# A change to a kernel

A Trainium2 kernel in Tile for eight cores. Each change is traced through the code before it is run; then its result is given, and at the end why.

## The reference

~~~python
import numpy as np
import jax
import jax.numpy as jnp
def _softmax(x, axis=-1):
    return jax.nn.softmax(x, axis=axis)
def _gelu(x):
    return jax.nn.gelu(x, approximate=True)
def _silu(x):
    return jax.nn.silu(x)
def _sigmoid(x):
    return jax.nn.sigmoid(x)
def _layernorm(x, axis=-1, eps=1e-05):
    m = jnp.mean(x, axis=axis, keepdims=True)
    v = jnp.var(x, axis=axis, keepdims=True)
    return (x - m) / jnp.sqrt(v + eps)
def _scatter_add(tgt, idx, src, axis=0):
    return tgt.at[idx].add(src)
def _segment_sum(src, seg, n):
    return jax.ops.segment_sum(src, seg, n)
kernel_name = 'mk_adj_resnorm_d1_adj_r2_546442'
def setup_float32(seed: int=0):
    np.random.seed(seed)
    _w = jnp.asarray
    def _rec_inputs():
        import jax
        import jax.numpy as jnp
        _gk = jax.random.key(0)
        x = 7.22e-05 + 1 * jax.random.normal(jax.random.fold_in(_gk, 1), (16, 512, 256), jnp.float32)
        _w = (1.0 + jnp.arange(512, dtype=jnp.float32)) ** (-0.5)
        _w = _w / _w.mean()
        _pij = jnp.clip(0.0078125 * _w[:, None] * _w[None, :], 0.0, 1.0)
        _a = jax.random.uniform(jax.random.fold_in(_gk, 2), (512, 512)) < _pij
        _a = jnp.logical_or(_a, jnp.swapaxes(_a, -1, -2))
        _a = jnp.logical_or(_a, jnp.eye(512, dtype=bool))
        _af = _a.astype(jnp.float32)
        _af = _af * jax.random.uniform(jax.random.fold_in(_gk, 3), (512, 512), jnp.float32, 0.05, 0.00390622)
        adj = _af
        return (x, adj)
    x, adj = _rec_inputs()
    def _L0_gnn_setup():
        import jax, jax.numpy as jnp
        import numpy as np
        B, N, D, T = (64, 128, 256, 3)
        def _lin(v, W, b):
            return jnp.einsum('...i,oi->...o', v, W) + b
        key = jax.random.key(0)
        ks = jax.random.split(key, 12)
        s2 = 1.0 / np.sqrt(2 * D)
        s1 = 1.0 / np.sqrt(D)
        return {'x': jax.random.normal(ks[0], (B, N, D), jnp.float32), 'in_mat': jax.random.uniform(ks[1], (N, N), jnp.float32) / N, 'out_mat': jax.random.uniform(ks[2], (N, N), jnp.float32) / N, 'w3_w': jax.random.normal(ks[3], (D, 2 * D), jnp.float32) * s2, 'w3_b': jnp.zeros((D,), jnp.float32), 'u3_w': jax.random.normal(ks[4], (D, D), jnp.float32) * s1, 'u3_b': jnp.zeros((D,), jnp.float32), 'w4_w': jax.random.normal(ks[5], (D, 2 * D), jnp.float32) * s2, 'w4_b': jnp.zeros((D,), jnp.float32), 'w5_w': jax.random.normal(ks[6], (D, 2 * D), jnp.float32) * s2, 'w5_b': jnp.zeros((D,), jnp.float32), 'u5_w': jax.random.normal(ks[7], (D, D), jnp.float32) * s1, 'u5_b': jnp.zeros((D,), jnp.float32)}
    _L0_gnn_all = _L0_gnn_setup()
    _L0_gnn_in = {k: v for k, v in _L0_gnn_all.items() if k in ('w3_w', 'w3_b', 'u3_w', 'u3_b', 'w4_w', 'w4_b', 'w5_w', 'w5_b', 'u5_w', 'u5_b')}
    del _L0_gnn_all
    return {'x': x, 'adj': adj, 'L0_gnn_w3_w': _L0_gnn_in['w3_w'], 'L0_gnn_w3_b': _L0_gnn_in['w3_b'], 'L0_gnn_u3_w': _L0_gnn_in['u3_w'], 'L0_gnn_u3_b': _L0_gnn_in['u3_b'], 'L0_gnn_w4_w': _L0_gnn_in['w4_w'], 'L0_gnn_w4_b': _L0_gnn_in['w4_b'], 'L0_gnn_w5_w': _L0_gnn_in['w5_w'], 'L0_gnn_w5_b': _L0_gnn_in['w5_b'], 'L0_gnn_u5_w': _L0_gnn_in['u5_w'], 'L0_gnn_u5_b': _L0_gnn_in['u5_b']}
def reference_float32(x, adj, L0_gnn_w3_w, L0_gnn_w3_b, L0_gnn_u3_w, L0_gnn_u3_b, L0_gnn_w4_w, L0_gnn_w4_b, L0_gnn_w5_w, L0_gnn_w5_b, L0_gnn_u5_w, L0_gnn_u5_b):
    import jax
    import jax.numpy as jnp
    def _L0_gnn_ref(x, in_mat, out_mat, w3_w, w3_b, u3_w, u3_b, w4_w, w4_b, w5_w, w5_b, u5_w, u5_b):
        import jax, jax.numpy as jnp
        import numpy as np
        B, N, D, T = (64, 128, 256, 3)
        def _lin(v, W, b):
            return jnp.einsum('...i,oi->...o', v, W) + b
        h = x
        for _ in range(T):
            a_in = jnp.einsum('nm,bmd->bnd', in_mat, h)
            a_out = jnp.einsum('nm,bmd->bnd', out_mat, h)
            av = jnp.concatenate([a_in, a_out], axis=-1)
            z = jax.nn.sigmoid(_lin(av, w3_w, w3_b) + _lin(h, u3_w, u3_b))
            r = jax.nn.sigmoid(_lin(av, w4_w, w4_b) + _lin(h, u3_w, u3_b))
            hv = jnp.tanh(_lin(av, w5_w, w5_b) + _lin(r * h, u5_w, u5_b))
            h = (1.0 - z) * h + z * hv
        return h
    x = _layernorm(x + _L0_gnn_ref(x, adj, adj, L0_gnn_w3_w, L0_gnn_w3_b, L0_gnn_u3_w, L0_gnn_u3_b, L0_gnn_w4_w, L0_gnn_w4_b, L0_gnn_w5_w, L0_gnn_w5_b, L0_gnn_u5_w, L0_gnn_u5_b), axis=-1)
    return x
_drawn_inputs = setup_float32
def setup_float32(seed=0):
    import zlib
    import numpy as np
    out = dict(_drawn_inputs(seed))
    spreads = {'L0_gnn_w3_b': (0.0, 0.46),
     'L0_gnn_u3_b': (0.0, 0.406),
     'L0_gnn_w4_b': (0.0, 0.8),
     'L0_gnn_w5_b': (0.0, 0.1),
     'L0_gnn_u5_b': (0.0, 0.1)}
    factors = {'L0_gnn_w3_w': 2.889, 'L0_gnn_w4_w': 7.03}
    for name, (base, spread) in spreads.items():
        noise = np.random.default_rng([zlib.crc32(name.encode()), seed]).standard_normal(out[name].shape)
        drawn = base * np.exp(spread * noise) if base else spread * noise
        out[name] = jnp.asarray(drawn.astype(out[name].dtype))
    for name, factor in factors.items():
        out[name] = (out[name] * factor).astype(out[name].dtype)
    return out
def setup_inputs():
    return {k: jnp.asarray(v).astype(jnp.bfloat16) for k, v in setup_float32(0).items()}
def reference(**inputs):
    out = reference_float32(**{k: v.astype(jnp.float32) for k, v in inputs.items()})
    return jax.tree.map(lambda v: v.astype(jnp.bfloat16), out)
~~~

## The kernel

This version passes the check below.

~~~python
from concourse import bass, mybir
from concourse.masks import make_identity
from concourse.replica_groups import get_cc_xor_peer_info
BF = mybir.dt.bfloat16
F32 = mybir.dt.float32
I32 = mybir.dt.int32
ACT = mybir.ActivationFunctionType
ALU = mybir.AluOpType
EPS = 1e-5
T = 3
GROUPS = [list(range(8))]
PIECES = [(b, t) for b in range(2) for t in range(4)]
NEAR_FAR = (2, 3, 4, 5, 6, 7)
ARRIVALS = [(ci, lo, hi) for ci in range(8) for lo, hi in ([(1, 3), (4, 7)] if ci in NEAR_FAR else [(1, 7)])]
def input_shard_spec():
    return {"x": (("core_a", "core_b", "hbm"), None, None)}
def kernel(tc, ins, outs):
    nc = tc.nc
    out = outs[0]
    x, adj = ins["x"], ins["adj"]
    with (
        tc.sbuf_pool(name="c", bufs=1) as c,
        tc.sbuf_pool(name="w", bufs=2) as w,
        tc.sbuf_pool(name="s", bufs=4) as s,
        tc.psum_pool(name="pa", bufs=2) as pa,
        tc.psum_pool(name="pr", bufs=2) as pr,
        tc.psum_pool(name="pv", bufs=2) as pv,
        tc.psum_pool(name="pt", bufs=2) as pt,
        tc.manual_schedule(engines={mybir.EngineType.PE, mybir.EngineType.DVE, mybir.EngineType.Activation, mybir.EngineType.Pool}),
    ):
        xt = [c.tile([128, 4, 256], BF, name=f"x{b}") for b in range(2)]
        xv = [x[b].rearrange("(t p) d -> p t d", t=4) for b in range(2)]
        adj_sb = c.tile([128, 4, 512], BF, name="adj_sb")
        adjv = adj.rearrange("(t p) m -> p t m", t=4)
        adjT = c.tile([128, 4, 512], BF, name="adjT")
        xT = [c.tile([128, 2, 512], BF, name=f"xT{b}") for b in range(2)]
        rawT = {n: c.tile([128, 4, 256], BF, name=f"raw_{n}") for n in ("w4", "w5")}
        raw_w3 = c.tile([128, 2, 512], BF, name="raw_w3")
        WT = {n: c.tile([128, 2, 256], BF, name=f"{n}T") for n in ("u3", "w4", "w5", "d", "u5")}
        def wT(dst, n):
            nc.sync.dma_start_transpose(out=dst[:], in_=ins[f"L0_gnn_{n}_w"][:, :])
        nc.sync.dma_start(out=adj_sb[:, 0:1, :], in_=adjv[:, 0:1, :])
        nc.scalar.dma_start(out=adj_sb[:, 1:2, :], in_=adjv[:, 1:2, :])
        nc.sync.dma_start(out=adj_sb[:, 2:3, :], in_=adjv[:, 2:3, :])
        nc.scalar.dma_start(out=adj_sb[:, 3:4, :], in_=adjv[:, 3:4, :])
        dummy = c.tile([128, 512], BF, name="dummy")
        nc.vector.memset(dummy[:], 0.0)
        warm = s.tile([128, 1], F32, name="warm")
        nc.scalar.activation(warm[:], dummy[:, 0:1], ACT.Sigmoid)
        nc.sync.dma_start(out=xt[0][:], in_=xv[0])
        nc.sync.dma_start_transpose(out=xT[0][:], in_=x[0, :, :])
        wT(WT["u3"], "u3")
        wT(rawT["w4"], "w4")
        wT(rawT["w5"], "w5")
        wT(WT["u5"], "u5")
        nc.sync.dma_start(out=xt[1][:], in_=xv[1])
        nc.sync.dma_start_transpose(out=xT[1][:], in_=x[1, :, :])
        ident = c.tile([128, 128], BF, name="ident")
        make_identity(nc, ident[:])
        brows = c.tile([128, 128], BF, name="brows")
        nc.gpsimd.memset(brows[:], 0.0)
        for i, n in enumerate(("w3", "u3", "w4", "w5", "u5")):
            nc.gpsimd.dma_start(out=brows[2 * i:2 * i + 2, :], in_=ins[f"L0_gnn_{n}_b"].rearrange("(o p) -> o p", p=128))
        nc.gpsimd.dma_start(out=raw_w3[:], in_=ins["L0_gnn_w3_w"].rearrange("(o p) k -> p o k", p=128))
        nident = c.tile([128, 128], BF, name="nident")
        nc.gpsimd.tensor_scalar(nident[:], ident[:], -1.0, None, ALU.mult)
        zero = c.tile([128, 1], F32, name="zero")
        nc.gpsimd.memset(zero[:], 0.0)
        mhalf = c.tile([128, 2], F32, name="mhalf")
        nc.gpsimd.memset(mhalf[:], -0.5)
        bias = c.tile([128, 3, 2], F32, name="bias")
        bcol = c.tile([128, 5, 2], F32, name="bcol")
        def bias_cols():
            ps = pt.tile([128, 128], BF, name="ps_t")
            nc.tensor.transpose(ps[:], brows[:], ident[:])
            nc.vector.tensor_copy(bcol[:], ps[:, 0:10].rearrange("p (i o) -> p i o", o=2))
            for i, (a, b) in enumerate(((0, 1), (2, 1), (3, 4))):
                nc.gpsimd.tensor_add(bias[:, i, :], bcol[:, a, :], bcol[:, b, :])
        brow = c.tile([128, 256], BF, name="brow")
        nc.gpsimd.memset(brow[:], 0.0)
        for i, n in enumerate(("w5", "u5")):
            nc.sync.dma_start(out=brow[i:i + 1, :], in_=ins[f"L0_gnn_{n}_b"].rearrange("(a d) -> a d", a=1))
        ones = c.tile([128, 128], BF, name="ones")
        nc.gpsimd.memset(ones[:], 1.0)
        recv = [c.tile([128, 8, 256], BF, name=f"recv{i}") for i in range(len(PIECES))]
        ybf = [t[:, 0, :] for t in recv]
        stats9 = [c.tile([128, 9], F32, name=f"stats{i}") for i in range(len(PIECES))]
        for n in (512, 512, 512, 512, 256):
            ps = pv.tile([128, n], F32, name="ps_v")
            nc.tensor.matmul(ps[:], dummy[:, 0:128], dummy[:, 0:n], start=True, stop=True)
        def evac(o, i, eng):
            if eng == "v":
                nc.vector.tensor_copy(o, i)
            else:
                nc.scalar.copy(o, i)
        for t in range(4):
            ps = (pt if t % 2 else pa).tile([128, 4, 128], BF, name="ps_t" if t % 2 else "ps_a")
            for k in range(4):
                nc.tensor.transpose(ps[:, k, :], adj_sb[:, t, k * 128:(k + 1) * 128], ident[:])
            evac(adjT[:, :, t * 128:(t + 1) * 128], ps[:], "vavv"[t])
        s_w3 = c.tile([128, 2, 256], BF, name="s_w3")
        hT = [xT[0], xT[1]]
        htok = [xt[0], xt[1]]
        def mm(ps, W, src, o, start=False, stop=False):
            for k in range(2):
                nc.tensor.matmul(ps[:], W[:, k, o * 128:(o + 1) * 128], src[k], start=start and k == 0, stop=stop and k == 1, skip_group_check=True)
        class Step:
            def __init__(self, b, cols):
                self.b, self.cols = b, cols
                self.n = n = cols.stop - cols.start
                self.h = [hT[b][:, k, cols] for k in range(2)]
                self.aT = w.tile([128, 2, n], BF, name=f"aT_{n}")
                self.r = w.tile([128, 2, n], BF, name=f"r_{n}")
                self.z = w.tile([128, 2, n], BF, name=f"z_{n}")
                self.v = w.tile([128, 2, n], BF, name=f"v_{n}")
                self.rh = w.tile([128, 2, n], BF, name=f"rh_{n}")
                self.new = w.tile([128, 2, n], BF, name=f"new{b}_{n}")
            def agg(self, d, width=512):
                ps = pa.tile([128, self.n], F32, name="ps_a")
                for j in range(0, 512, width):
                    for k in range(4):
                        nc.tensor.matmul(ps[:, j:j + width], htok[self.b][:, k, d * 128:(d + 1) * 128], adjT[:, k, j:j + width], start=j == k == 0, stop=k == 3, skip_group_check=True)
                evac(self.aT[:, d, :], ps[:], "a")
            def hu(self):
                self.a = [self.aT[:, k, :] for k in range(2)]
                self.R = [pr.tile([128, self.n], F32, name="ps_r") for _ in range(2)]
                for o in range(2):
                    mm(self.R[o], WT["u3"], self.h, o, start=True)
            def w4(self):
                for o in range(2):
                    mm(self.R[o], WT["w4"], self.a, o, stop=True)
                    nc.scalar.activation(self.r[:, o, :], self.R[o][:], ACT.Sigmoid, bias=bias[:, 1, o:o + 1])
            def reset(self):
                for o in range(2):
                    nc.vector.tensor_mul(self.rh[:, o, :], self.r[:, o, :], self.h[o])
            def gate_r(self):
                self.w4()
                self.reset()
            def gate_v(self):
                self.V = [pv.tile([128, self.n], F32, name="ps_v") for _ in range(2)]
                for o in range(2):
                    mm(self.V[o], WT["w5"], self.a, o, start=True)
            def gate_z(self):
                for o in range(2):
                    mm(self.R[o], WT["d"], self.a, o, stop=True)
                    nc.scalar.activation(self.z[:, o, :], self.R[o][:], ACT.Sigmoid, bias=bias[:, 0, o:o + 1])
                nc.vector.tensor_mul(self.r[:], self.z[:], hT[self.b][:, :, self.cols])
                nc.vector.tensor_sub(self.r[:], hT[self.b][:, :, self.cols], self.r[:])
            def cand(self):
                for o in range(2):
                    mm(self.V[o], WT["u5"], [self.rh[:, k, :] for k in range(2)], o, stop=True)
                    nc.scalar.activation(self.v[:, o, :], self.V[o][:], ACT.Tanh, bias=bias[:, 2, o:o + 1])
            def zv(self, o):
                nc.vector.tensor_mul(self.v[:, o, :], self.v[:, o, :], self.z[:, o, :])
            def state(self, o):
                nc.vector.tensor_add(self.new[:, o, :], self.v[:, o, :], self.r[:, o, :])
            def out_v(self):
                self.cand()
                for o in range(2):
                    self.zv(o)
                    self.state(o)
            def to_tok(self):
                ht = w.tile([128, 4, 256], BF, name=f"htok{self.b}")
                for o in range(2):
                    nc.sync.dma_start_transpose(out=ht[:, :, o * 128:(o + 1) * 128], in_=self.new[:, o, :])
                return ht
        class Norm:
            def tok(self, t, src, I=None, start=False, stop=False):
                for o in range(2):
                    nc.tensor.matmul(self.Y[t][:, o * 128:(o + 1) * 128], src[:, o, t * 128:(t + 1) * 128], (I or ident)[:], start=start and o == 0, stop=stop, skip_group_check=True)
            def stats(self, t):
                self.st[t] = stats9[self.ci + t]
                nc.vector.bn_stats(self.st[t][:, 0:6], self.Y[t])
            def aggr(self, t):
                nc.vector.bn_aggr(self.mv[:, t, :], self.st[t][:])
            def rstd(self, t):
                nc.gpsimd.tensor_tensor(self.rs[:, t:t + 1], self.mv[:, t, 1:2], mhalf[:, 0:1], ALU.pow)
            def sd(self, t):
                nc.scalar.activation(self.rs[:, t:t + 1], self.mv[:, t, 1:2], ACT.Sqrt, bias=zero[:])
            def inv(self, t):
                nc.vector.reciprocal(self.rs[:, t:t + 1], self.rs[:, t:t + 1])
            def neg(self, t):
                self.nm = s.tile([128, 1], F32, name="nm")
                nc.vector.scalar_tensor_tensor(self.nm[:], self.mv[:, t, 0:1], -1.0, self.rs[:, t:t + 1], ALU.mult, ALU.mult)
            def apply(self, t, engine):
                mv, rs, y, ps = self.mv[:, t, 0:1], self.rs[:, t:t + 1], ybf[self.ci + t], self.Y[t]
                if engine == "a":
                    nc.scalar.activation(y, ps, ACT.Identity, bias=self.nm[:], scale=rs)
                else:
                    nc.vector.tensor_scalar(y, ps, mv, rs, ALU.subtract, ALU.mult)
            def center(self, t):
                nc.vector.tensor_scalar(ybf[self.ci + t], self.Y[t], self.mv[:, t, 0:1], None, ALU.subtract)
            def scale(self, t):
                nc.vector.tensor_scalar(ybf[self.ci + t], ybf[self.ci + t], self.rs[:, t:t + 1], None, ALU.mult)
        class Last(Norm):
            def __init__(self, b, t0, nt, hx):
                self.b, self.nt, self.n = b, nt, nt * 128
                self.cols = slice(t0 * 128, (t0 + nt) * 128)
                self.ci = b * 4 + t0
                self.h = [hT[b][:, k, self.cols] for k in range(2)]
                self.hf = hT[b][:, :, self.cols]
                self.hx = hx
                for n in ("l_a", "l_r", "l_z", "l_v", "l_rh", "l_p"):
                    setattr(self, n[2:], w.tile([128, 2, self.n], BF, name=f"{n}{self.n}"))
                self.V, self.st, self.Y = [None] * 2, [None] * 2, [None] * 2
                self.mv = s.tile([128, 2, 2], F32, name="mv")
                self.rs = s.tile([128, 2], F32, name="rs")
            def agg(self, engines):
                if self.nt == 2:
                    P = [pa.tile([128, 256], F32, name="ps_a")[:] for _ in range(2)]
                else:
                    A = pa.tile([128, 2, 128], F32, name="ps_a")
                    P = [A[:, d, :] for d in range(2)]
                for d in range(2):
                    for k in range(4):
                        nc.tensor.matmul(P[d], htok[self.b][:, k, d * 128:(d + 1) * 128], adjT[:, k, self.cols], start=k == 0 and (self.nt == 2 or d == 0), stop=k == 3, skip_group_check=True)
                    if self.nt == 2:
                        evac(self.a[:, d, :], P[d], engines[d])
                if self.nt == 1:
                    evac(self.a[:], A[:], engines)
            def front(self):
                if self.nt == 2:
                    self.R = [pr.tile([128, 256], F32, name="ps_r")[:] for _ in range(2)]
                else:
                    R = pr.tile([128, 2, 128], F32, name="ps_r")
                    self.R = [R[:, o, :] for o in range(2)]
                for o in range(2):
                    for k in range(2):
                        nc.tensor.matmul(self.R[o], WT["u3"][:, k, o * 128:(o + 1) * 128], self.h[k], start=k == 0 and (self.nt == 2 or o == 0), stop=False, skip_group_check=True)
            def gate(self, os, W, dst, bi):
                for o in os:
                    for k in range(2):
                        nc.tensor.matmul(self.R[o], WT[W][:, k, o * 128:(o + 1) * 128], self.a[:, k, :], start=False, stop=k == 1, skip_group_check=True)
                for o in os:
                    nc.scalar.activation(dst[:, o, :], self.R[o], ACT.Sigmoid, bias=bias[:, bi, o:o + 1])
            def gate_r(self):
                for os in ([0], [1]) if self.nt == 2 else ([0, 1],):
                    self.gate(os, "w4", self.r, 1)
            def gate_z(self, *os):
                self.gate(os, "d", self.z, 0)
            def rhm(self, sl=slice(0, 2)):
                nc.vector.tensor_mul(self.rh[:, sl, :], self.r[:, sl, :], self.hf[:, sl, :])
            def gate_v(self, o):
                if o == 0:
                    self.V = pv.tile([128, 2, 256], F32, name="ps_v")
                mm(self.V[:, o, :], WT["w5"], [self.a[:, k, :] for k in range(2)], o, start=o == 0)
            def out_k(self, k):
                for o in range(2):
                    nc.tensor.matmul(self.V[:, o, :], WT["u5"][:, k, o * 128:(o + 1) * 128], self.rh[:, k, :], start=False, stop=k == 1, skip_group_check=True)
            def tanh(self):
                for o in range(2):
                    nc.scalar.activation(self.v[:, o, :], self.V[:, o, :], ACT.Tanh, bias=bias[:, 2, o:o + 1])
            def zv(self):
                nc.vector.tensor_sub(self.p[:], self.v[:], self.hf)
                nc.vector.tensor_mul(self.v[:], self.p[:], self.z[:])
            def residual(self):
                nc.vector.tensor_add(self.v[:], self.v[:], self.hx)
            def gate_vt(self, i):
                sl = slice(i * 128, i * 128 + 128)
                V = pv.tile([128, 2, 128], F32, name="ps_v")
                for o in range(2):
                    mm(V[:, o, :], WT["w5"], [self.a[:, k, sl] for k in range(2)], o, start=o == 0)
                    nc.tensor.matmul(V[:, o, :], brow[:, o * 128:(o + 1) * 128], ones[:], start=False, stop=False, skip_group_check=True)
                self.V[i] = V
            def out_vt(self, i):
                sl = slice(i * 128, i * 128 + 128)
                for o in range(2):
                    mm(self.V[i][:, o, :], WT["u5"], [self.rh[:, k, sl] for k in range(2)], o, stop=True)
                nc.scalar.activation(self.v[:, :, sl], self.V[i][:], ACT.Tanh)
            def zh(self):
                nc.vector.tensor_mul(self.p[:], self.z[:], self.hf)
            def hx_zh(self):
                nc.vector.tensor_sub(self.hx, self.hx, self.p[:])
            def zvt(self, i):
                sl = slice(i * 128, i * 128 + 128)
                nc.vector.tensor_mul(self.v[:, :, sl], self.v[:, :, sl], self.z[:, :, sl])
            def tok_s(self, t):
                self.Y[t] = pt.tile([128, 256], F32, name="ps_t")[:]
                self.tok(t, self.v, start=True, stop=True)
            def tok_x(self, t):
                pool, name = (pt, "ps_t") if self.nt == 2 else (pa, "ps_a")
                self.Y[t] = pool.tile([128, 256], F32, name=name)[:]
                self.tok(t, self.hx, start=True)
        def h_plus_x(b, t0, eng):
            hx = c.tile([128, 2, 256], BF, name=f"hx{b}{t0}")
            cols = slice(t0 * 128, t0 * 128 + 256)
            eng.tensor_add(hx[:], hT[b][:, :, cols], xT[b][:, :, cols])
            return hx
        def halves_sum(n):
            for o in range(2):
                sl = slice(o * 128, (o + 1) * 128)
                nc.vector.tensor_add(WT[n][:, :, sl], rawT[n][:, 0:2, sl], rawT[n][:, 2:4, sl])
        full = slice(0, 512)
        A = Step(0, full)
        A.agg(0, 128)
        bias_cols()
        A.agg(1)
        A.hu()
        nc.vector.tensor_add(s_w3[:], raw_w3[:, :, 0:256], raw_w3[:, :, 256:512])
        ps = pt.tile([128, 2, 256], BF, name="ps_t")
        for k in range(2):
            for o in range(2):
                nc.tensor.transpose(ps[:, k, o * 128:(o + 1) * 128], s_w3[:, o, k * 128:(k + 1) * 128], ident[:])
        halves_sum("w4")
        A.w4()
        halves_sum("w5")
        nc.vector.tensor_sub(WT["d"][:], ps[:], WT["w4"][:])
        A.reset()
        A.gate_v()
        A.gate_z()
        A.out_v()
        seq = [(1, i, full, None) for i in range(1)]
        for i in range(1, T - 1):
            seq += [(0, i, full, None), (1, i, full, None)]
        def finish(st):
            htok[st.b] = st.to_tok()
            hT[st.b] = st.new
        finish(A)
        for t in stats9:
            nc.gpsimd.memset(t[:, 6:8], 0.0)
            nc.gpsimd.memset(t[:, 8:9], 256 * EPS)
        for b, i, cols, _ in seq:
            S = Step(b, cols)
            S.agg(0)
            S.agg(1)
            S.hu()
            S.gate_r()
            S.gate_v()
            S.gate_z()
            if (b, i) != (1, T - 2):
                S.out_v()
                finish(S)
                if (b, i) == (0, T - 2):
                    hx00, hx02 = (h_plus_x(0, t0, nc.gpsimd) for t0 in (0, 2))
        S.cand()
        C0 = Last(0, 0, 2, hx00[:])
        C0.agg("aa")
        C0.front()
        C0.gate_r()
        S.zv(0)
        S.state(0)
        S.zv(1)
        C0.rhm(slice(0, 1))
        S.state(1)
        C0.rhm(slice(1, 2))
        finish(S)
        hx10 = h_plus_x(1, 0, nc.gpsimd)
        with tc.collective(replica_groups=GROUPS, shared_outs=[t[:, 1:8] for t in recv], sems=len(ARRIVALS)) as cc:
            ov = out.rearrange("(r b) (t p) d -> b t p r d", b=2, t=4)
            def send(*cis):
                for arm in tc.SwitchCoreId([mybir.EngineType.Pool]):
                    rank = arm.logical % 8
                    if rank:
                        peer = get_cc_xor_peer_info(arm.logical, rank, node_id_4=arm.node_id_4)
                        for ci in cis:
                            g = next(i for i, (cj, lo, hi) in enumerate(ARRIVALS) if cj == ci and lo <= rank <= hi)
                            cc.remote_dma(recv[ci][:, rank], ybf[ci], remote_sem=cc.sems[g], pid=peer.peer_pid, routing_id=peer.peer_routing_id, dma_engine_mask=peer.peer_dma_mask)
                    elif 0 in cis:
                        cc.wait_entry_barrier(synchronizes=[t[:, 1:8] for t in recv])
            def store(*cis):
                for arm in tc.SwitchCoreId([mybir.EngineType.Pool, mybir.EngineType.SP]):
                    if arm.logical % 8:
                        continue
                    inc = [bin(get_cc_xor_peer_info(arm.logical + r, r, node_id_4=arm.node_id_4).peer_dma_mask).count("1") if r else 0 for r in range(8)]
                    for i, (ci, lo, hi) in enumerate(ARRIVALS):
                        if ci not in cis:
                            continue
                        b, t = PIECES[ci]
                        cc.wait_inc(cc.sems[i], sum(inc[lo:hi + 1]), acquire=[recv[ci][:, lo:hi + 1]])
                        lo = lo if lo > 1 else 0
                        nc.sync.dma_start(out=ov[b, t, :, lo:hi + 1, :], in_=recv[ci][:, lo:hi + 1])
            C1, C2 = Last(0, 2, 2, hx02[:]), Last(1, 0, 2, hx10[:])
            def new_v(L, P=None):
                L.gate_v(0)
                L.gate_v(1)
                if P:
                    P.tok_s(0)
                    P.tok_s(1)
                L.gate_z(0)
                L.out_k(0)
                L.gate_z(1)
                L.out_k(1)
                L.tanh()
            hx12 = h_plus_x(1, 2, nc.vector)
            new_v(C0)
            C1.agg("va")
            C1.front()
            C0.zv()
            C0.residual()
            C1.gate_r()
            C1.rhm(slice(0, 1))
            C1.rhm(slice(1, 2))
            new_v(C1, C0)
            C0.stats(0)
            C0.aggr(0)
            C0.rstd(0)
            C0.stats(1)
            C0.aggr(1)
            C0.rstd(1)
            C0.apply(0, "v")
            C2.agg("va")
            C0.neg(1)
            C0.apply(1, "a")
            send(0)
            send(1)
            store(0, 1)
            C2.front()
            C1.zv()
            C1.tok_x(0)
            C2.gate_r()
            C1.tok(0, C1.v, stop=True)
            C1.tok_x(1)
            C1.tok(1, C1.v, stop=True)
            C2.gate_vt(0)
            C1.stats(0)
            C1.aggr(0)
            C1.rstd(0)
            C2.rhm()
            C1.stats(1)
            C1.neg(0)
            C1.aggr(1)
            C1.rstd(1)
            C2.gate_z(0)
            C2.gate_z(1)
            C2.gate_vt(1)
            C1.apply(0, "a")
            send(2)
            C2.zh()
            C2.hx_zh()
            C1.neg(1)
            C2.out_vt(0)
            C2.out_vt(1)
            D, E = (Last(1, 2 + i, 1, hx12[:, :, i * 128:(i + 1) * 128]) for i in range(2))
            D.agg("a")
            C1.apply(1, "a")
            E.agg("a")
            C2.zvt(0)
            C2.zvt(1)
            store(2, 3)
            send(3)
            C2.tok_x(0)
            C2.tok(0, C2.v, stop=True)
            for L in (D, E):
                L.front()
                L.gate_r()
            C2.tok_x(1)
            C2.tok(1, C2.v, stop=True)
            C2.stats(0)
            C2.aggr(0)
            C2.rstd(0)
            C2.center(0)
            D.rhm()
            C2.stats(1)
            C2.scale(0)
            C2.aggr(1)
            E.rhm()
            C2.rstd(1)
            send(4)
            D.gate_z(0, 1)
            D.gate_vt(0)
            D.out_vt(0)
            E.gate_z(0, 1)
            E.gate_vt(0)
            D.zh()
            D.zvt(0)
            C2.neg(1)
            C2.apply(1, "a")
            E.zh()
            store(4, 5)
            send(5)
            D.tok_x(0)
            D.tok(0, D.p, nident)
            D.tok(0, D.v, stop=True)
            E.out_vt(0)
            D.stats(0)
            D.aggr(0)
            D.rstd(0)
            E.tok_x(0)
            E.tok(0, E.p, nident)
            E.zvt(0)
            E.tok(0, E.v, stop=True)
            D.center(0)
            D.scale(0)
            E.stats(0)
            E.aggr(0)
            E.sd(0)
            E.center(0)
            E.inv(0)
            E.scale(0)
            store(6, 7)
            send(6, 7)
~~~

## The check

Each version is built for the chip and then run in the instruction-level simulator with its race detector on. The run must end, and the outputs must be finite and agree with the reference within bounds. A version can fail by a data race, a semaphore race, a deadlock, NaN or inf, wrong values, a read of memory that it has not written, or a refusal by the build. The simulator fills memory that was never written with NaN and refuses most reads of bytes that still belong to an earlier tile. Tile gives a tile its slot at its first write; tiles of one tag take their slots in the order in which the code first writes them, while other ready work may be reordered; a deadlock over slots is found when the kernel is built.

## Change 1, to the kernel above

~~~diff
--- before.py
+++ after.py
@@ -64,8 +64,6 @@
         nc.gpsimd.dma_start(out=raw_w3[:], in_=ins["L0_gnn_w3_w"].rearrange("(o p) k -> p o k", p=128))
         nident = c.tile([128, 128], BF, name="nident")
         nc.gpsimd.tensor_scalar(nident[:], ident[:], -1.0, None, ALU.mult)
-        zero = c.tile([128, 1], F32, name="zero")
-        nc.gpsimd.memset(zero[:], 0.0)
         mhalf = c.tile([128, 2], F32, name="mhalf")
         nc.gpsimd.memset(mhalf[:], -0.5)
         bias = c.tile([128, 3, 2], F32, name="bias")
@@ -175,10 +173,6 @@
                 nc.vector.bn_aggr(self.mv[:, t, :], self.st[t][:])
             def rstd(self, t):
                 nc.gpsimd.tensor_tensor(self.rs[:, t:t + 1], self.mv[:, t, 1:2], mhalf[:, 0:1], ALU.pow)
-            def sd(self, t):
-                nc.scalar.activation(self.rs[:, t:t + 1], self.mv[:, t, 1:2], ACT.Sqrt, bias=zero[:])
-            def inv(self, t):
-                nc.vector.reciprocal(self.rs[:, t:t + 1], self.rs[:, t:t + 1])
             def neg(self, t):
                 self.nm = s.tile([128, 1], F32, name="nm")
                 nc.vector.scalar_tensor_tensor(self.nm[:], self.mv[:, t, 0:1], -1.0, self.rs[:, t:t + 1], ALU.mult, ALU.mult)
@@ -192,6 +186,10 @@
                 nc.vector.tensor_scalar(ybf[self.ci + t], self.Y[t], self.mv[:, t, 0:1], None, ALU.subtract)
             def scale(self, t):
                 nc.vector.tensor_scalar(ybf[self.ci + t], ybf[self.ci + t], self.rs[:, t:t + 1], None, ALU.mult)
+            def center_neg(self, t):
+                nc.scalar.activation(ybf[self.ci + t], self.Y[t], ACT.Identity, bias=self.mv[:, t, 0:1], scale=-1.0)
+            def scale_neg(self, t):
+                nc.vector.tensor_scalar(ybf[self.ci + t], ybf[self.ci + t], self.rs[:, t:t + 1], -1.0, ALU.mult, ALU.mult)
         class Last(Norm):
             def __init__(self, b, t0, nt, hx):
                 self.b, self.nt, self.n = b, nt, nt * 128
@@ -479,13 +477,13 @@
             E.tok(0, E.p, nident)
             E.zvt(0)
             E.tok(0, E.v, stop=True)
-            D.center(0)
-            D.scale(0)
+            D.center_neg(0)
+            D.scale_neg(0)
+            send(6)
             E.stats(0)
             E.aggr(0)
-            E.sd(0)
+            E.rstd(0)
             E.center(0)
-            E.inv(0)
+            store(6, 7)
             E.scale(0)
-            store(6, 7)
-            send(6, 7)
+            send(7)
~~~

### Trace

1. The diff, in order.
- Hunk 1 removes the tile `zero` and its Pool memset (SBUF pool `c`).
- Hunk 2 removes the methods `sd` and `inv`, which wrote `rs` from `mv`.
- Hunk 3 adds `center_neg` (ScalarE, PSUM `Y[t]` to `ybf`, bias `mv[:, t, 0:1]`, scale -1.0) and `scale_neg` (VectorE, in place on `ybf`, times `rs`, times -1.0).
- Hunk 4, for D (piece 6): `center`/`scale` become `center_neg`/`scale_neg`, and `send(6)` moves up directly behind them.
- Hunk 4, for E (piece 7): `sd`/`inv` become `rstd`, `store(6, 7)` moves between `E.center(0)` and `E.scale(0)`, and `send(7)` ends the kernel.

2. Does anything still read the removed names? `zero` was read only in `sd`: `ACT.Sqrt, bias=zero[:]`. The calls `E.sd(0)` and `E.inv(0)` are removed in the last hunk. Nothing dangles, and the lost memset feeds no other reader.

3. Is `center_neg` legal and correct? `D.Y[0]` is a `pa` tile of [128, 256] F32, one 1 KiB region in a bank. The Trainium skill's ScalarE page gives `out = func(scale * in + bias)`, with bias as a per-partition pointer, and ScalarE may read PSUM. The output is `-Y + mean`, bf16, into SBUF `recv[6][:, 0, :]`. The bias `mv[:, 0, 0:1]` comes from `D.aggr(0)`, earlier in the code. `scale_neg` then gives `(mean - Y) * rs * -1 = (Y - mean) * rs`. The sign is right, and `rs` comes from `D.rstd(0)`, also earlier. The operand pair of pointer scalar and immediate is F32 on both sides. This closes.

4. Could `center_neg` on ScalarE collide in a PSUM bank with another engine? D's Y has its own `pa` slot; E's Y is the next `pa` tile, and two live tiles have separate banks. The last TensorE write to D's bank is `D.tok(0, D.v, stop=True)`, before `D.stats(0)`. `bn_stats` on VectorE also reads this bank, but `center_neg` reads `mv`, which `D.aggr(0)` writes after the stats. That data chain orders the two readers.

5. Is `E.rstd(0)` equal to the removed pair? It is `mv[:, 0, 1:2]` to the power `mhalf` = -0.5, on Pool, all operands in SBUF. `mhalf` is memset to -0.5 near the start. `sd` plus `inv` gave 1/sqrt of the same value. Equal; Pool touches no PSUM here.

6. Does `send(6)` before `E.rstd(0)` stall Pool? For ranks 1 to 7 it reads `ybf[6]`, so it needs `D.scale_neg(0)`, whose inputs are already produced by instructions before it. It needs nothing of E. On rank 0 the branch `elif 0 in cis` is false for (6,), so no barrier is added. Splitting `send(6, 7)` leaves one `remote_dma` per piece and rank, so the semaphore totals are unchanged: piece 6 has groups (1,3) and (4,7), likewise piece 7, and `inc[lo:hi + 1]` sums the same ranks.

7. What does `store(6, 7)` read, and who has written it? The loop visits (6,1,3), (6,4,7), (7,1,3), (7,4,7). For the first and third, `lo = lo if lo > 1 else 0` makes `lo` 0. So the third issues `nc.sync.dma_start(out=ov[b, t, :, 0:4, :], in_=recv[7][:, 0:4])` with (b, t) = (1, 3). Slot 0 of `recv[7]` is `ybf[7]`, core 0's own piece.

8. Writers of `ybf[7]` in code order: `E.center(0)` writes `Y - mean`; then comes the store; then `E.scale(0)` multiplies by `rs` in place. Is some other write putting the normalised value there before the store? `E.apply` is never called, and `scale` is the only instruction that applies `rs` to piece 7. In code order the store therefore reads the centred but unscaled block.

9. Could the scale run first on the machine anyway? Dependencies follow the traced order: the store is a reader after `center`, and the later `E.scale(0)` writes the same bytes, a write after a read. So the scale must wait for the store, including its wait for the arrivals of piece 7. The final memory then holds scaled values in SBUF, but DRAM already has the unscaled ones, and no later store repeats piece 7.

10. Does that order make a cycle? On core 0, `E.scale(0)` waits for the store, which waits on `cc.sems` for peers' piece 7. On the peers the store arm is skipped by `if arm.logical % 8: continue`, so their `E.scale(0)` is not held for arrivals, and `send(7)` follows. Core 0 sends no piece to them. `E.rstd(0)` stands before the store on Pool, so a Pool wait in the arm does not hold it back. No cycle closes.

11. Is the read unordered, a race? The write-after-read edge is of the kind tracked for all tile accesses, and the earlier `center` orders the read behind it. Peers write slots 1 to 7 only, so slot 0 has no remote writer. Piece 6 is safe: `D.scale_neg(0)` precedes the store. On peers, `send(7)` follows `E.scale(0)`, so their blocks arrive normalised.

12. How large is the error? Core 0's 128 rows of b = 1, t = 3 come out as `Y - mean` instead of `(Y - mean) * rs`. `Y` is x plus the gated state; x has unit deviation and the state correlates with it through `(1 - z) * h`, so the deviation of the sum is above 1. The block is too large by that row deviation, tens of percent: finite, and far over bf16 rounding.

13. Weighing: the sign change, bank use, Pool order and semaphore totals close. The moved store is certain on every schedule, because the code order fixes that `recv[7][:, 0]` is read before it is scaled. A race is possible only if that edge went untracked around the core switch. The forecast is wrong values in one of 64 row blocks of the output.

Verdict before the run: it gives wrong values (chance of passing: 4 in 100).

### Result

The version gave wrong values.

~~~text
AssertionError: relative error 2.744954e-02 > 2e-2
assert 0.02744953755377984 < 0.02
~~~

## Trying a fix

Steps 7 to 9 found it: `store(6, 7)` precedes `E.scale(0)`, so one block leaves unscaled. That likely explains the relative error 2.744954e-02 against 2e-2. The repair must place piece 7's store after the scale; swapping the two lines does this and keeps the split sends.

~~~diff
--- before.py
+++ after.py
@@ -485,5 +485,5 @@
             E.rstd(0)
             E.center(0)
+            E.scale(0)
             store(6, 7)
-            E.scale(0)
             send(7)
~~~

With the swap, the store reads `recv[7][:, 0:4]` after `E.scale(0)`, so core 0's last block leaves normalised. Pieces and counts stay as they were, and no tile is added. `send(7)` still follows the store, as the passing kernel had it. The remaining risk is a second fault hidden by the wrong values, in the early `send(6)` or in the negated centring of D; both close on paper, so a pass is likely. Chance of passing: 92 in 100.

The patched version passed the check.

The pass confirms that scaling piece 7 before its store cures the fault; the patched version was not run on a chip. The patch adds only the order that the normalised slot needs. It gives up one line of the change, the store's place above `E.scale(0)`, and keeps the rest. The code shows no other fault to mend. That this block made up the whole printed error stays likely: no run measured it alone.

## Why change 1 failed

The deciding rule is Tile's: outside a `tile_critical` body, accesses to the same bytes of a tile, at least one of them a write, keep their traced order, so the scale, a write after the store's read, waits for it. `cc.wait_inc` acquires only slots 1 and up and gives slot 0 no further value. Before the change, `E.scale(0)` stood above the store. A chip would be harmed too: the synchronised program itself stores the unscaled rows (not run).

The trace in hindsight. The forecast was right, by the right cause; steps 7 to 9 decided it. Step 10 has false words, "so a Pool wait in the arm does not hold it back": `cc.wait_inc` on these `cc.sems`, without `block_collective`, executes nothing, so no such Pool wait exists; each store waits for its own group's count. Its conclusion of no cycle stands. The recounts of 64 blocks, four piece groups and slice `0:4` agree with the code. The result bears out step 11 and settles the doubt about a race left in step 13: the run reached the value comparison. The patched version keeps `center_neg`, `E.rstd(0)` and `send(6)`, and its pass agrees with the conclusions of steps 3 to 6, though no run tested those hunks alone.

To carry over. When a store or another read is moved up past writes, check that for all the bytes it copies the write whose value it must carry still stands before it, since tracked ordering otherwise preserves the earlier value faithfully.
